# A change to a kernel

A Trainium2 kernel in raw Bass. Each change is traced through the code before it is run; then its result is given, and at the end why.

## The inputs

From the reference program:

~~~python
kernel_name = 'mk_adaln_d2_jaxref_r8_021c7c'
~~~

The reference program's inputs, by name, type and shape:

~~~text
L0_attn_x: float32 [4, 256, 512]
L0_attn_wq: float32 [512, 512]
L0_attn_wk: float32 [512, 128]
L0_attn_wv: float32 [512, 128]
L0_attn_wo: float32 [512, 512]
L0_ffn_gate_w: float32 [16, 512]
L0_ffn_w_gate_up: float32 [16, 256, 512]
L0_ffn_w_down: float32 [16, 512, 128]
L0_ffn_shared_w_gate_up: float32 [1024, 512]
L0_ffn_shared_w_down: float32 [512, 512]
L0_c: float32 [4, 512]
L0_wmod: float32 [512, 3072]
L1_attn_Wq: float32 [4096, 512]
L1_attn_bq: float32 [4096]
L1_attn_Wk: float32 [1024, 512]
L1_attn_bk: float32 [1024]
L1_attn_Wv: float32 [1024, 512]
L1_attn_bv: float32 [1024]
L1_attn_Wo: float32 [512, 4096]
L1_attn_M: float32 [8, 128, 128]
L1_attn_z: float32 [8, 128]
L1_ffn_gate_w: float32 [1376, 512]
L1_ffn_up_w: float32 [1376, 512]
L1_ffn_down_w: float32 [512, 1376]
L1_ffn_gate_scale: float32 []
L1_ffn_up_scale: float32 []
L1_ffn_down_scale: float32 []
L1_c: float32 [4, 512]
L1_wmod: float32 [512, 3072]
~~~

## The kernel

This version passes the check below. Parts that the changes do not touch are left out, as marked.

~~~python
from contextlib import ExitStack
import numpy as np
import concourse.bass as bass
from concourse import mybir
FP = mybir.dt.float32
FR = mybir.dt.float32r
BF = mybir.dt.bfloat16
U32 = mybir.dt.uint32
ALU = mybir.AluOpType
ACT = mybir.ActivationFunctionType
AX = mybir.AxisListType
P = 128
D = 512
KC = D // P
B, S = 4, 256
T = B * S
HALF = T // 2
TH = HALF // P
# ... lines 19 to 24 left out
E = 16
SHARED = 4
# ... lines 27 to 30 left out
UP_W = KC * 2 * P
MZ = KC * P
MZ_W = P + 2
HEAD_W = KC * P + MZ_W + G1 * D
EPS = 1e-5
# ... lines 36 to 42 stand in the diff
_at = 0
for _kind in (FFN0, HEADS, FFN1):
    for _half in range(2):
        SEGMENTS.append((_kind, _half, _at, N_STEPS[_kind]))
        _at += N_STEPS[_kind]
HEAD0 = 2 * N_STEPS[FFN0]
# ... lines 49 to 63 left out
def build(nc, d):
    ctx = ExitStack()
    with ctx:
        def sem(name):
            return ctx.enter_context(nc.semaphore(name))
        def sb(name, shape, dt=FP, where=ctx):
            return where.enter_context(nc.sbuf_tensor(name, shape, dt))
        x = sb("x", [P, T // P, D])
        act_hi = sb("act_hi", [P, KC, T], FR)
        act_lo = sb("act_lo", [P, KC, T], FR)
        wmod = sb("wmod", [P, 2, KC, D])
        xn = sb("xn", [P, TH, D])
        h32 = sb("h32", [P, 2, KC, S])
        ident = sb("ident", [P, P])
# ... lines 78 to 86 left out
        modc = sb("modc", [P, 2, MOD_CH * KC, B])
        sign = sb("sign", [B, D])
        stats = sb("stats", [P, TH, 6])
        mv = sb("mv", [P, TH, 2])
        var_eps = sb("var_eps", [P, TH])
        rstd = sb("rstd", [P, TH])
        mv0 = sb("mv0", [P, T // P, 2])
        rstd0 = sb("rstd0", [P, T // P])
        minus_half = sb("minus_half", [P, TH])
        scales = sb("scales", [P, 3])
        one = sb("one", [P, 1])
        bq = sb("bq", [P, H1])
# ... lines 99 to 106 stand in the diff
        wqkv_hi = sb("wqkv_hi", [P, KC, QKV], FR, early)
        wqkv_lo = sb("wqkv_lo", [P, KC, QKV], FR, early)
        xa_hi = sb("xa_hi", [P, KC, S], FR, early)
        xa_lo = sb("xa_lo", [P, KC, S], FR, early)
        q_parts = sb("q_parts", [P, 2, NH, 4, HD], FR, early)
        k_parts = sb("k_parts", [P, 2, NKV, 4, HD], FR, early)
        v_next = sb("v_next", [P, 2, NKV, HD], FP, early)
        v1 = sb("v1", [P, 2, NKV, VW], FP, early)
        row_max = sb("row_max", [P, 2, REP], FP, early)
        rsum = sb("rsum", [P, 2, 16], FP, early)
        loading = ExitStack()
        wqkv_in = sb("wqkv_in", [P, KC, QKV], FP, loading)
        wo_in = sb("wo_in", [P, KC, D], FP, loading)
        loading.close()
        q_stack = sb("q_stack", [P, 2, PAIRS, P], FR, early)
        k_stack = sb("k_stack", [P, NKV // 2, S], FR, early)
        shifted = sb("shifted", [P, 2, REP, S], FP, early)
        probsT = sb("probsT", [P, 2, 2, REP * P], FP, early)
# ... lines 125 to 130 left out
        inner_hi = sb("inner_hi", [P, 2, HALF], FR)
        inner_lo = sb("inner_lo", [P, 2, HALF], FR)
        share = sb("share", [P, 2, HALF])
        below = sb("below", [P, HALF])
        sig = sb("sig", [P, HALF])
        sig_hi = sb("sig_hi", [P, HALF], FR)
        sig_lo = sb("sig_lo", [P, HALF], FR)
        den = sb("den", [P, 2, 2])
        rden = sb("rden", [P, 2, 2])
        logits = sb("logits", [P, TH, E])
        top8 = sb("top8", [P, TH, 8])
        top_at = sb("top_at", [P, TH, 8], U32)
        top_f = sb("top_f", [P, TH, 2])
        gap = sb("gap", [P, TH])
        e2 = sb("e2", [P, TH])
        w1 = sb("w1", [P, TH])
        w2 = sb("w2", [P, TH])
# ... lines 148 to 153 stand in the diff
        sums = h32[0:VW, 1].rearrange("v k s -> v (k s)").rearrange("v (r q) -> v r q", r=2)
        ps = ctx.enter_context(nc.psum_tensor("ps", [P, 8, 512], FP))
        x_in = [sem(f"x_in{h}") for h in range(2)]
        small_in = sem("small_in")
# ... lines 158 to 160 left out
        wmod_in = [sem(f"wmod_in{r}") for r in range(2)]
        w_arrived = [sem(f"w_arrived{r}") for r in range(2)]
        ones_stored = sem("ones_stored")
        comb_stored = sem("comb_stored")
# ... lines 165 to 171 left out
        mod_mm = sem("mod_mm")
        row_ev = sem("row_ev")
        mod_turned = sem("mod_turned")
        mod_cols = sem("mod_cols")
        gate_row_done = sem("gate_row_done")
        gate_mm = sem("gate_mm")
        gate_ev = sem("gate_ev")
# ... lines 179 to 185 left out
        h32_done = sem("h32_done")
        act_hi_done = sem("act_hi_done")
        act_lo_done = sem("act_lo_done")
        gw_split = sem("gw_split")
# ... lines 190 to 209 left out
        heads_turned = sem("heads_turned")
        heads_hi = sem("heads_hi")
        heads_taken = sem("heads_taken")
        proj_done = sem("proj_done")
# ... lines 214 to 219 stand in the diff
        comb_done = sem("comb_done")
        comb_turned = sem("comb_turned")
        comb_ev = sem("comb_ev")
        group_pair = sem("group_pair")
# ... lines 224 to 249 left out
        def mod_used(at):
            l, q = at // MOD_CH, at % MOD_CH
            return (gate_row_done, 2 * l + (1 if q == 2 else 2)) if q in (2, 5) else \
                (mod_turned, cols_count(l, q) + 1)
        def half_tiles(half):
            return range(half * TH, (half + 1) * TH)
# ... lines 256 to 259 left out
        def chunk_of(a, i):
            kind, _, base, _ = next(s for s in SEGMENTS if s[2] <= a < s[2] + s[3])
            return kind, a - base + 2 * i
        @block.sync
# ... lines 264 to 274 stand in the diff
            sp.dma_start(scales[:], d["scales"].to_broadcast([P, 3])).then_inc(late_in, 16)
# ... lines 276 to 282 stand in the diff
                if a == 0:
                    sp.wait_ge(proj_done, 2)
                if a >= 2:
                    sp.wait_ge(down_lo, a - 1 + 2 * i)
                kind, c = chunk_of(a, i)
                width = HEAD_W if kind == HEADS else FFN_W
                sp.dma_start(w_in[:, a % 2, 0:width], d["chunks"][kind][c]).then_inc(w_arrived[a % 2], 16)
            for _, _, base, n in SEGMENTS:
                steps(sp, base, n, load)
            for h in range(2):
                sp.wait_ge(resid_done, 7 + h)
                sp.dma_start(d["out"][:, h * TH:(h + 1) * TH], x[:, h * TH:(h + 1) * TH]).then_inc(out_stored, 16)
            sp.wait_ge(out_stored, 32)
        @block.gpsimd
        def _(pool):
            g = nc.gpsimd
            g.memset(ident[:], 0.0).then_inc(const_zero, 1)
# ... lines 300 to 313 left out
            def ln_root(n):
# ... lines 315 to 317 left out
                g.tensor_scalar(var_eps[:], var, EPS, 1.0, ALU.add, ALU.mult).then_inc(ln_eps, 1)
                pool.wait_ge(ln_eps, n + 1)
                g.tensor_tensor(root, var_eps[:], minus_half[:], ALU.pow).then_inc(ln_rstd, 1)
            def rest_of_batch(c):
                pool.wait_ge(act_hi_done, c + 1)
                g.tensor_tensor(xa_lo[:], h32[:, 0], xa_hi[:].bitcast(FP), ALU.subtract).then_inc(act_lo_done, 1)
            def rest_of_act(m):
                b = m % B
                pool.wait_ge(act_hi_done, m + 1)
                cols = slice(b * S, (b + 1) * S)
                g.tensor_tensor(act_lo[:, :, cols], h32[:, m % 2], act_hi[:, :, cols].bitcast(FP),
                                ALU.subtract).then_inc(act_lo_done, 1)
            def rest_of_weights(a, i):
                kind = kind_of(a)
                r = a % 2
                if kind == HEADS:
# ... lines 334 to 336 left out
                    g.tensor_tensor(w_in[:, r, q:q + 2 * D], w_in[:, r, q:q + 2 * D],
                                    w_in[:, r, q + 2 * D:q + 4 * D], ALU.add).then_inc(group_pair, 1)
                    pool.wait_ge(group_pair, k + 1 + 2 * i)
                    g.tensor_tensor(w_in[:, r, q:q + D], w_in[:, r, q:q + D],
                                    w_in[:, r, q + D:q + 2 * D], ALU.add).then_inc(group_sum, 1)
# ... lines 342 to 345 left out
                g.tensor_tensor(w_lo[:, r, 0:used], w_in[:, r, 0:used], w_hi[:, r, 0:used].bitcast(FP),
                                ALU.subtract).then_inc(up_lo, 1)
                pool.wait_ge(down_hi, a + 1 + 2 * i)
                g.tensor_tensor(w_lo[:, r, UP_W:UP_W + D], w_in[:, r, down:down + D],
                                w_hi[:, r, UP_W:UP_W + D].bitcast(FP), ALU.subtract).then_inc(down_lo, 1)
# ... lines 351 to 370 left out
        def _(act):
            a_ = nc.scalar
            act.wait_ge(small_in, 2 * 16)
            a_.activation(silu_c[:], cond[:], ACT.Silu).then_inc(silu_c_done, 1)
            def take_row(at):
                act.wait_ge(mod_mm, at + 1)
                if at >= 2:
                    done, count = mod_used(at - 2)
                    act.wait_ge(done, count)
                a_.activation(mod_row[:, at % 2], ps[0:B, MOD_BANK[at], :], ACT.Copy).then_inc(row_ev, 1)
            def split_act(m):
                b = m % B
                act.wait_ge(h32_done, m + 1)
                a_.activation(act_hi[:, :, b * S:(b + 1) * S], h32[:, m % 2], ACT.Copy).then_inc(act_hi_done, 1)
            def split_batch(c):
                act.wait_ge(h32_done, c + 1)
                a_.activation(xa_hi[:], h32[:, 0], ACT.Copy).then_inc(act_hi_done, 1)
            def split_qkv(c, j):
                act.wait_ge(qkv_mm, 2 * c + (j + 1))
                a_.activation(q_parts[:, j, :, 0::2, :], ps[:, 4, :].rearrange("p (h e) -> p h e", e=HD)
                              .unsqueeze(2).to_broadcast([P, NH, 2, HD]), ACT.Copy)
                k = ps[:, 5, 0:P].rearrange("p (g e) -> p g e", e=HD)
                a_.activation(k_parts[:, j, :, 0:2, :], k.unsqueeze(2).to_broadcast([P, NKV, 2, HD]),
                              ACT.Copy).then_inc(qkv_hi_done, 1)
            def take_q(c, iblk):
                act.wait_ge(q_turned, 4 * c + (2 * iblk + 1))
                a_.activation(q_stack[:, iblk, 0:PAIRS // 2, :], ps[:, 4:6, :], ACT.Copy).then_inc(q_ev, 1)
            def take_k(c):
                act.wait_ge(k_turned, c + 1)
                a_.activation(k_stack[:, 0:2, :].rearrange("p g t -> p (g t)"), ps[:, 4, :], ACT.Copy).then_inc(k_ev, 1)
            take_row(0)
            take_row(1)
# ... lines 403 to 420 stand in the diff
                    if n >= 2:
                        act.wait_ge(sums_turned, UNITS * b + (n - 1))
                    a_.activation(sums[:, n % 2], ps[0:VW, 6, :], ACT.Copy).then_inc(sums_ev, 1)
                for n in range(UNITS):
# ... lines 425 to 428 left out
                    a_.activation(probsT[:, n % 2, 0:nj, :], ps[:, 2 * (n % 2):2 * (n % 2) + nj, :], ACT.Exp,
# ... lines 430 to 434 left out
                    for j in range(2):
                        if more and n + 1 == PROJECT[j]:
                            split_qkv(b + 1, j)
# ... lines 438 to 444 left out
                act.wait_ge(heads_turned, b + 1)
                a_.activation(act_hi[:, :, b * S:(b + 1) * S] if isinstance(b, int) else act_hi[:, :, bass.ts(b, S)],
                              ps[:, 4:6, :].rearrange("p c (m s) -> p (c m) s", s=S),
                              ACT.Copy).then_inc(heads_hi, 1)
# ... lines 449 to 454 stand in the diff
                if c == 2:
# ... lines 456 to 470 stand in the diff
                act.wait_ge(w_arrived[r], 16 * (a // 2 + 1) + 16 * i)
                if a >= 2:
                    act.wait_ge(up_done, a - 1 + 2 * i)
                a_.activation(w_hi[:, r, 0:used], w_in[:, r, 0:used], ACT.Copy).then_inc(up_hi, 1)
            def split_down(a, i):
                kind, r = kind_of(a), a % 2
                at = MZ + MZ_W if kind == HEADS else UP_W
                if kind == HEADS:
                    act.wait_ge(group_sum, a - HEAD0 + 1 + 2 * i)
                if a >= 2:
                    act.wait_ge(down_done, a - 1 + 2 * i)
                a_.activation(w_hi[:, r, UP_W:UP_W + D], w_in[:, r, at:at + D], ACT.Copy).then_inc(down_hi, 1)
            def split_inner(a, i):
# ... lines 484 to 499 stand in the diff
                    c = a - half * N_STEPS[FFN0] + 2 * i
                    if a >= 2:
                        act.wait_ge(inner_done, a - 1 + 2 * i)
                    act.dma_start(share[:, r], d["comb"][bass.ds(c, 1), half * HALF:(half + 1) * HALF]
                                  .to_broadcast([P, HALF])).then_inc(share_in[r], 16)
# ... lines 505 to 509 left out
                a_.activation(silu[:, r], ps[:, 2 * r, :], ACT.Silu, scale=gate_scale).then_inc(silu_done, 1)
                act.wait_ge(inner_done, k + 1 + 2 * i)
                split_inner(a, i)
            def head_step(a, i, s):
                r, k = a % 2, a - HEAD0
                if s != 0:
                    act.wait_ge(ret_turned, retrieved_before(a) + 2 * i)
                    act.wait_ge(down_done, a - 2 + 2 * i)
                    a_.activation(inner_hi[:, 1 - r], ps[:, 2 * (1 - r), :], ACT.Copy).then_inc(inner_hi_done, 1)
# ... lines 519 to 521 left out
                a_.activation(silu[:, 0], below[:], ACT.Exp).then_inc(elu_done, 1)
# ... lines 523 to 525 left out
                a_.activation(sig_hi[:], sig[:], ACT.Copy).then_inc(sig_hi_done, 1)
            def retrieved_before(a):
                return a - HEAD0
            def last_retrieved(a):
                act.wait_ge(ret_turned, a - HEAD0 + 1)
                act.wait_ge(down_done, a - 1)
                a_.activation(inner_hi[:, a % 2], ps[:, 2 * (a % 2), :], ACT.Copy).then_inc(inner_hi_done, 1)
            split_up(0, 0)
            split_down(0, 0)
# ... lines 535 to 541 stand in the diff
                    if kind == HEADS:
                        head_step(a, i, s)
                    else:
                        ffn_step(a, i, half, kind == FFN0)
                    if a < LAST_STEP:
# ... lines 547 to 552 stand in the diff
        @block.vector
        def _(dve):
            v = nc.vector
            links = [0]
            def link(ins):
                links[0] += 1
                ins.then_inc(router, 1)
                dve.wait_ge(router, links[0])
            dve.wait_ge(const_ready, 3)
            v.tensor_copy(ident_r[:], ident[:])
            v.tensor_copy(ident_bf[:], ident[:])
            v.tensor_copy(causal_bf[:], causal[:]).then_inc(const_bf, 1)
            def mod_columns(l, q):
                dve.wait_ge(mod_turned, cols_count(l, q) + 1)
                v.tensor_scalar(modc[:, l, q * KC:(q + 1) * KC, :],
                                ps[:, MOD_BANK[MOD_CH * l + q], 0:KC * B].rearrange("p (m b) -> p m b", b=B),
                                1.0 if q in (1, 4) else 0.0, None, ALU.add).then_inc(mod_cols, 1)
            def make_gate(l, w):
                at = MOD_CH * l + (2, 5)[w]
                dve.wait_ge(row_ev, at + 1)
                if l == 1:
                    dve.wait_ge(gate_mm, w + 1)
                row = mod_row[:, at % 2]
                link(v.tensor_scalar(sign[:], row, 0.0, 2.0, ALU.is_ge, ALU.mult))
                gate = gate_row[:, w]
                link(v.scalar_tensor_tensor(gate, sign[:], -1.0, row, ALU.add, ALU.mult))
                link(v.tensor_scalar(gate, gate, 0.25, None, ALU.max))
                v.scalar_tensor_tensor(gate, sign[:], -1.0, gate, ALU.add, ALU.mult).then_inc(gate_row_done, 1)
                dve.wait_ge(gate_row_done, 2 * l + w + 1)
            def norm(n):
                tiles = half_tiles(n % 2)
                if n < 2:
                    dve.wait_ge(x_in[n % 2], 16)
                for j, t in enumerate(tiles):
                    v.bn_stats(stats[:, j, :], x[:, t, :]).then_inc(ln_tmp, 1)
                dve.wait_ge(ln_tmp, TH * (n + 1))
                for j, t in enumerate(tiles):
                    ins = v.bn_aggr(mv0[:, t, :] if n < 2 else mv[:, j, :], stats[:, j, :])
                ins.then_inc(ln_stats, 1)
                dve.wait_ge(ln_stats, n + 1)
                if n < 2:
                    return
                dve.wait_ge(ln_rstd, n + 1)
                for j, t in enumerate(tiles):
                    ins = v.tensor_scalar(xn[:, j, :], x[:, t, :], mv[:, j, 0:1], rstd[:, j:j + 1],
                                          ALU.subtract, ALU.mult)
                ins.then_inc(ln_xn, 1)
# ... lines 600 to 605 left out
            def modulate_batch(c):
# ... lines 607 to 612 left out
                ins.then_inc(h32_done, 1)
            def rest_of_qkv(c, j):
                dve.wait_ge(qkv_hi_done, 2 * c + (j + 1))
                q = ps[:, 4, :].rearrange("p (h e) -> p h e", e=HD)
                v.tensor_tensor(q_parts[:, j, :, 1::2, :], q.unsqueeze(2).to_broadcast([P, NH, 2, HD]),
                                q_parts[:, j, :, 0::2, :].bitcast(FP), ALU.subtract)
                k = ps[:, 5, 0:P].rearrange("p (g e) -> p g e", e=HD)
                v.tensor_tensor(k_parts[:, j, :, 2:4, :], k.unsqueeze(2).to_broadcast([P, NKV, 2, HD]),
                                k_parts[:, j, :, 0:2, :].bitcast(FP), ALU.subtract)
                v.tensor_copy(v_next[:, j], ps[:, 5, P:2 * P].rearrange("p (g e) -> p g e", e=HD)).then_inc(qkv_lo_done, 1)
# ... lines 623 to 632 left out
            def modulate(m, banks):
                ln, b = m // B, m % B
                l, q = ln // 2, 3 * (ln % 2)
                dve.wait_ge(turned, m + 1)
                if m >= 2:
                    dve.wait_ge(act_lo_done, m - 1)
                for k in range(KC):
                    src = ps[:, banks + k // 2, (k % 2) * S:(k % 2 + 1) * S]
                    ins = v.tensor_scalar(h32[:, m % 2, k, :], src, modc[:, l, (q + 1) * KC + k, b:b + 1],
                                          modc[:, l, q * KC + k, b:b + 1], ALU.mult, ALU.add)
                ins.then_inc(h32_done, 1)
            def residual(seq, gate, down_scale, bank):
                for j, t in enumerate(half_tiles(seq % 2)):
                    ins = v.scalar_tensor_tensor(xn[:, j, :], ps[:, bank + j, :], down_scale,
                                                 gate[:, t // 2, :], ALU.mult, ALU.mult)
                ins.then_inc(addend_done, 1)
                dve.wait_ge(addend_done, seq + 1)
                tiles = half_tiles(seq % 2)
                v.tensor_tensor(x[:, tiles[0]:tiles[0] + TH, :], x[:, tiles[0]:tiles[0] + TH, :], xn[:],
                                ALU.add).then_inc(resid_done, 1)
                dve.wait_ge(resid_done, seq + 1)
            norm(0)
            mod_columns(0, 0)
            mod_columns(0, 1)
            dve.wait_ge(mod_cols, 2)
# ... lines 658 to 681 stand in the diff
                    iblk = q // 2
                    dve.wait_ge(sums_turned, UNITS * b + (4 * q + 4))
                    o = ps[:, 7, 0:16 * VW].rearrange("p (h e) -> p h e", e=VW)
# ... lines 685 to 689 left out
                for n in range(UNITS):
# ... lines 691 to 698 left out
                    v.tensor_tensor(shifted[:, r, :, 0:w].rearrange("p (c h) s -> p c h s", c=2), sc,
                                    row_max[:, r, :].rearrange("p (c h) -> p c h", c=2).unsqueeze(3)
                                    .to_broadcast([P, 2, 2, w]), ALU.subtract).then_inc(shift_done, 1)
# ... lines 702 to 709 left out
                    for j in range(2):
                        if more and n == PROJECT[j]:
                            rest_of_qkv(b + 1, j)
# ... lines 713 to 720 left out
                lo = act_lo[:, :, b * S:(b + 1) * S] if isinstance(b, int) else act_lo[:, :, bass.ts(b, S)]
                hi = act_hi[:, :, b * S:(b + 1) * S] if isinstance(b, int) else act_hi[:, :, bass.ts(b, S)]
                v.tensor_tensor(lo, ps[:, 4:6, :].rearrange("p c (m s) -> p (c m) s", s=S),
                                hi.bitcast(FP), ALU.subtract).then_inc(heads_taken, 1)
# ... lines 725 to 748 stand in the diff
                v.tensor_tensor(gap[:], top8[:, :, 1], top8[:, :, 0], ALU.subtract).then_inc(gap_done, 1)
                link(v.tensor_copy(top_f[:], top_at[:, :, 0:2]))
                dve.wait_ge(e2_done, h + 1)
                link(v.tensor_scalar(w2[:], e2[:], 1.0, None, ALU.add))
                link(v.reciprocal(w1[:], w2[:]))
                link(v.tensor_tensor(w2[:], w1[:], e2[:], ALU.mult))
                for j in range(TH):
                    v.tensor_scalar(pick1[:, j, :], iota_e[:], top_f[:, j, 0:1], w1[:, j:j + 1], ALU.is_equal, ALU.mult)
# ... lines 757 to 762 stand in the diff
                    dve.wait_ge(down_done, a - 1 + 2 * i)
            def ffn_step(a, i, layer0):
                r = a % 2
# ... lines 766 to 776 left out
                v.tensor_tensor(inner_lo[:, r], inner[:, r], inner_hi[:, r].bitcast(FP),
                                ALU.subtract).then_inc(inner_lo_done, 1)
            def rest_of_retrieved(a, i):
                rest_of_inner(a, i)
                v.tensor_tensor(inner_lo[:, a % 2], ps[:, 2 * (a % 2), :], inner_hi[:, a % 2].bitcast(FP),
                                ALU.subtract).then_inc(inner_lo_done, 1)
            def head_step(a, i, s):
# ... lines 784 to 790 left out
                v.tensor_scalar(below[:], ps[:, 2 * r, :], bias, 0.0, ALU.add, ALU.min).then_inc(below_done, 1)
                v.tensor_scalar(silu[:, 1], ps[:, 2 * r, :], bias, 0.0, ALU.add, ALU.max).then_inc(above_done, 1)
# ... lines 793 to 796 left out
                v.tensor_tensor(sig[:], silu[:, 0], silu[:, 1], ALU.add).then_inc(sig_done, 1)
                dve.wait_ge(sig_hi_done, k + 1 + 2 * i)
                v.tensor_tensor(sig_lo[:], sig[:], sig_hi[:].bitcast(FP), ALU.subtract).then_inc(sig_lo_done, 1)
                dve.wait_ge(up_done, a + 1 + 2 * i)
                nd = [ps[:, c, 0:2 * MZ_W].rearrange("p (t w) -> p t w", w=MZ_W) for c in (1, 3)]
                for c in range(2):
                    ins = v.tensor_scalar(den[:, c, :], nd[c][:, :, P], DEN_EPS, None, ALU.add)
# ... lines 804 to 806 left out
                dve.wait_ge(rden_done, k + 1 + 2 * i)
                for c in range(2):
                    ins = v.tensor_tensor(inner[:, r, c * S:(c + 1) * S].rearrange("p (t e) -> p t e", t=2),
# ... lines 810 to 817 stand in the diff
                    else:
# ... lines 819 to 824 stand in the diff
                dve.wait_ge(down_done, base + n)
                gate = (gates[:, 1], gates[:, 0], gate1b[:])[kind]
                residual(2 + seg, gate, scales[:, 2:3] if kind == FFN1 else 1.0, 4)
                if seg < 4:
                    norm(4 + seg)
        @block.tensor
        def _(pe):
            t_ = nc.tensor
            def three(out, w, xs, first, last):
                t_.matmul(out, w[0], xs[0], start=first, stop=False)
                t_.matmul(out, w[0], xs[1], start=False, stop=False)
                return t_.matmul(out, w[1], xs[0], start=False, stop=last)
            def modulation(at):
                pe.wait_ge(wmod_in[at % 2], 16 * (at // 2 + 1))
                for k in range(KC):
                    ins = t_.matmul(ps[0:B, MOD_BANK[at], :], silu_c[:, at // MOD_CH, k, :], wmod[:, at % 2, k, :],
                                    start=k == 0, stop=k == KC - 1)
                ins.then_inc(mod_mm, 1)
            def turn_row(at):
                pe.wait_ge(row_ev, at + 1)
                for m in range(KC):
                    c = m * B
                    ins = t_.transpose(ps[:, MOD_BANK[at], c:c + B], mod_row[:, at % 2, m * P:(m + 1) * P],
                                       ident[0:B, 0:B])
                ins.then_inc(mod_turned, 1)
            def gate_rows(c):
                pe.wait_ge(gate_row_done, c + 1)
                if c >= 1:
                    pe.wait_ge(gate_ev, c)
                for b in range(B):
                    ins = t_.matmul(ps[:, b, :], row_of[:, b, :], gate_row[:, c % 2, :], start=True, stop=True)
                ins.then_inc(gate_mm, 1)
# ... lines 857 to 863 left out
            def turn_batch(c):
                pe.wait_ge(xn0_done, c + 1)
                for k in range(KC):
                    for j in range(2):
                        at = (k % 2) * S + j * P
                        ins = t_.transpose(ps[:, 4 + k // 2, at:at + P], xn[:, j, k * P:(k + 1) * P], ident[:])
                ins.then_inc(turned, 1)
            def project(c, j):
                pe.wait_ge(act_lo_done, c + 1)
                if j == 0:
                    pe.wait_ge(h32_done, c + 1)
                else:
                    pe.wait_ge(qkv_lo_done, 2 * c + 1)
                for bank, cols in ((4, slice(0, D)), (5, slice(D, QKV))):
                    for k in range(KC):
                        ins = three(ps[:, bank, 0:cols.stop - cols.start],
                                    (xa_hi[:, k, j * P:(j + 1) * P], xa_lo[:, k, j * P:(j + 1) * P]),
                                    (wqkv_hi[:, k, cols], wqkv_lo[:, k, cols]), k == 0, k == KC - 1)
                ins.then_inc(qkv_mm, 1)
            def stack_q(c, iblk, part):
# ... lines 884 to 890 left out
                for a in range(PAIRS // 2):
                    h = 2 * (part * PAIRS // 2 + a)
                    both = q_parts[:, iblk, h:h + 2, :, :].rearrange("p h a e -> p (h a e)")
                    ins = t_.matmul(ps[:, 4 + a // 4, (a % 4) * P:(a % 4 + 1) * P], both, ident_r[:],
                                    start=True, stop=True)
                ins.then_inc(q_turned, 1)
            def stack_k(c):
                pe.wait_ge(q_ev, 4 * c + 2)
                for a in range(NKV // 2):
                    for j in range(2):
                        both = k_parts[:, j, 2 * a:2 * a + 2, :, :].rearrange("p g a e -> p (g a e)")
                        at = (a % 2) * S + j * P
                        ins = t_.matmul(ps[:, 4 + a // 2, at:at + P], both, ident_r[:], start=True, stop=True)
# ... lines 904 to 906 left out
            modulation(0)
            modulation(1)
            turn_row(0)
# ... lines 910 to 927 stand in the diff
                pe.wait_ge(k_ev, 2 * b + 2)
                pe.wait_ge(q_ev, 4 * b + 2)
                def score(n):
# ... lines 931 to 936 left out
                    rows = slice(STACK * (gr % 2), STACK * (gr % 2 + 1))
                    for h in range(REP):
                        t_.matmul(ps[:, 2 * r + h // 2, (h % 2) * w:(h % 2 + 1) * w],
                                  q_stack[rows, iblk, gr // 2 * REP + h, :], k_stack[rows, gr // 2, 0:w],
                                  start=h % 2 == 0, stop=True, skip_group_check=True)
                    for c in range(2):
                        ins = t_.matmul(ps[:, 2 * r + c, 0:2 * w].rearrange("p (h s) -> p h s", h=2)[:, :, w - P:w],
# ... lines 944 to 1017 left out
            gate_rows(0)
            pe.wait_ge(heads_taken, B + 1)
            pe.wait_ge(wqkv_lo_done, 2)
            for half in range(2):
                if half == 1:
                    pe.wait_ge(gate_ev, 1)
                for j in range(TH):
                    t = half * TH + j
                    for k in range(KC):
                        ins = three(ps[:, 4 * (1 - half) + j, :],
# ... lines 1028 to 1074 stand in the diff
                pe.wait_ge(inner_lo_done, a + 1 + 2 * i)
                if s == 0:
                    pe.wait_ge(resid_done, seg + 2)
                last = s is not None and s == SEGMENTS[seg][3] - 1
                for j in range(TH):
# ... lines 1080 to 1082 left out
            def xs_of(half):
                cols = slice(half * HALF, (half + 1) * HALF)
                return lambda k: (act_hi[:, k, cols], act_lo[:, k, cols])
            def ffn_step(a, i, s, seg, half):
                r, xs = a % 2, xs_of(half)
                pe.wait_ge(up_lo, a + 1 + 2 * i)
                if a >= 2:
                    pe.wait_ge(inner_done_of(a - 2), inner_count(a - 2) + 1 + 2 * i)
# ... lines 1091 to 1098 left out
            def inner_done_of(a):
                return ret_done if kind_of(a) == HEADS else inner_done
            def inner_count(a):
                if kind_of(a) == HEADS:
                    return a - HEAD0
                return ffn_count(a)
# ... lines 1105 to 1110 left out
            def head_step(a, i, s, seg, half):
                r, xs, k_ = a % 2, xs_of(half), a - HEAD0
# ... lines 1113 to 1119 left out
                if s != 0:
                    down(a - 1, i, None if s is None else s - 1, seg)
# ... lines 1122 to 1124 left out
                for j in range(TH):
                    c = (j % 2) * MZ_W
                    ins = three(ps[:, 2 * (j // 2) + 1, c:c + MZ_W],
                                (sig_hi[:, j * P:(j + 1) * P], sig_lo[:, j * P:(j + 1) * P]),
# ... lines 1129 to 1141 stand in the diff
                        pe.wait_ge(ln_xn, m // 2 - 1)
                        if kind == HEADS:
                            pe.wait_ge(ret_done, a - HEAD0 + 1)
# ... lines 1145 to 1150 stand in the diff
                    turn_retrieved(a, 0)
                down(a, 0, n - 1, seg)
def _chunks(w_gate, w_up, w_down):
    gu = np.stack([w_gate, w_up])
# ... lines 1155 to 1158 left out
def kernel(**inputs):
# ... lines 1160 to 1166 left out
    rows = [slice(c * P, (c + 1) * P) for c in range(SHARED)]
# ... lines 1168 to 1197 left out
    d["comb"] = nc.dram_tensor("comb", [SHARED + E, T], FP, kind="Internal").ap()
# ... lines 1199 to 1202 left out
~~~

## The check

Each version is built for the chip and then run in the instruction-level simulator with its race detector on. The run must end, and the outputs must be finite and agree with the reference within bounds. A version can fail by a data race, a semaphore race, a deadlock, NaN or inf, wrong values, a read of memory that it has not written, or a refusal by the build. The simulator fills memory that was never written with NaN and refuses most reads of bytes that still belong to an earlier tile.

## Change 1, to the kernel above

~~~diff
--- before.py
+++ after.py
@@ -36,7 +36,9 @@
 DEN_EPS = 1e-6
 NEG = -1e30
 MOD_CH = 6
-MOD_BANK = (0, 1, 2, 3, 6, 7, 4, 5, 6, 0, 1, 2)
+ROUTE_BANK = (6, 2)
+SHARES_BANK = (6, 0)
+MOD_BANK = (0, 1, 2, 3, 6, 7, 4, 5, 6, 7, 4, 5)
 FFN0, HEADS, FFN1 = range(3)
 N_STEPS = {FFN0: SHARED + E, HEADS: H1, FFN1: (FF + P - 1) // P}
 SEGMENTS = []
@@ -99,8 +101,7 @@
         iota_e = sb("iota_e", [P, E])
         ones_row = sb("ones_row", [SHARED, P])
         gw = sb("gw", [P, KC, E])
-        gw_hi = sb("gw_hi", [P, KC, E], FR)
-        gw_lo = sb("gw_lo", [P, KC, E], FR)
+        gw_parts = sb("gw_parts", [P, KC, 2 * E], FR)
         early = ExitStack()
         wo_hi = sb("wo_hi", [P, KC, D], FR, early)
         wo_lo = sb("wo_lo", [P, KC, D], FR, early)
@@ -148,6 +149,7 @@
         pick1 = sb("pick1", [P, TH, E])
         pick2 = sb("pick2", [P, TH, E])
         combT = sb("combT", [E, HALF])
+        logitsT = sb("logitsT", [2 * E, HALF])
         gate1b = sb("gate1b", [P, B, D])
         gates = sb("gates", [P, 2, B, D])
         heads_out = xn[:, 2:4, :]
@@ -214,6 +216,9 @@
         addend_done = sem("addend_done")
         resid_done = sem("resid_done")
         logits_mm = sem("logits_mm")
+        logits_ev = sem("logits_ev")
+        logits_turned = sem("logits_turned")
+        logits_done = sem("logits_done")
         router = sem("router")
         gap_done = sem("gap_done")
         e2_done = sem("e2_done")
@@ -264,11 +269,14 @@
         def _(sp):
             for l in range(2):
                 sp.dma_start(cond[:, l], d["cond"][l]).then_inc(small_in, 16)
-            for j in range(2):
-                sp.dma_start(wmod[:, j], d["wmod"][0, j]).then_inc(wmod_in[j], 16)
-            for h in range(2):
-                sp.dma_start(x[:, h * TH:(h + 1) * TH], d["x"][:, h * TH:(h + 1) * TH]).then_inc(x_in[h], 16)
+            sp.dma_start(wmod[:, 0], d["wmod"][0, 0]).then_inc(wmod_in[0], 16)
+            sp.dma_start(x[:, 0:TH], d["x"][:, 0:TH]).then_inc(x_in[0], 16)
+            sp.dma_start(wmod[:, 1], d["wmod"][0, 1]).then_inc(wmod_in[1], 16)
             sp.dma_start(wqkv_in[:], d["wqkv"]).then_inc(wqkv_arrived, 16)
+            sp.dma_start(x[:, TH:2 * TH], d["x"][:, TH:2 * TH]).then_inc(x_in[1], 16)
+            for j in range(2, 4):
+                sp.wait_ge(mod_mm, j - 1)
+                sp.dma_start(wmod[:, j % 2], d["wmod"][0, j]).then_inc(wmod_in[j % 2], 16)
             sp.dma_start(wo_in[:], d["wo"]).then_inc(wo_arrived, 16)
             sp.dma_start(gw[:], d["gate_w"]).then_inc(late_in, 16)
             sp.dma_start(bq[:], d["bq"]).then_inc(late_in, 16)
@@ -276,7 +284,7 @@
             sp.wait_ge(ones_ready, 1)
             sp.dma_start(d["comb"][0:SHARED, :].rearrange("s (r t) -> s r t", t=P),
                          ones_row[:].unsqueeze(1).to_broadcast([SHARED, T // P, P])).then_inc(ones_stored, 16)
-            for j in range(2, 2 * MOD_CH):
+            for j in range(4, 2 * MOD_CH):
                 sp.wait_ge(mod_mm, j - 1)
                 sp.dma_start(wmod[:, j % 2], d["wmod"][j // MOD_CH, j % MOD_CH]).then_inc(wmod_in[j % 2], 16)
             def load(a, i, s):
@@ -403,18 +411,20 @@
             act.wait_ge(wqkv_arrived, 16)
             a_.activation(wqkv_hi[:], wqkv_in[:], ACT.Copy).then_inc(wqkv_hi_done, 1)
             split_batch(0)
+            split_qkv(0, 0)
+            take_row(2)
+            split_qkv(0, 1)
+            take_row(3)
             act.wait_ge(wo_arrived, 16)
             a_.activation(wo_hi[:], wo_in[:], ACT.Copy).then_inc(wqkv_hi_done, 1)
-            split_qkv(0, 0)
-            split_qkv(0, 1)
             act.wait_ge(const_ready, 1)
             act.wait_ge(wqkv_lo_done, 2)
             take_q(0, 0)
+            take_row(4)
             take_k(0)
-            for at in range(2, MOD_CH):
-                take_row(at)
             act.wait_ge(late_in, 3 * 16)
-            a_.activation(gw_hi[:], gw[:], ACT.Copy).then_inc(gw_split, 1)
+            a_.activation(gw_parts[:, :, 0:E], gw[:], ACT.Copy).then_inc(gw_split, 1)
+            take_row(5)
             def attend(b, more):
                 def take_sums(n):
                     act.wait_ge(pv_done, UNITS * b + (n + 1))
@@ -449,6 +459,19 @@
             with act.Fori(0, B - 1) as b:
                 attend(b, True)
             attend(B - 1, False)
+            def take_logits(h):
+                act.wait_ge(logits_mm, h + 1)
+                a_.activation(logitsT[:], ps[0:2 * E, ROUTE_BANK[h], :], ACT.Copy).then_inc(logits_ev, 1)
+            def soften(h):
+                act.wait_ge(gap_done, h + 1)
+                a_.activation(e2[:], gap[:], ACT.Exp).then_inc(e2_done, 1)
+            def store_shares(h):
+                act.wait_ge(comb_turned, h + 1)
+                if h == 1:
+                    act.wait_ge(comb_stored, 16)
+                a_.activation(combT[:], ps[0:E, SHARES_BANK[h], :], ACT.Copy).then_inc(comb_ev, 1)
+                act.wait_ge(comb_ev, h + 1)
+                act.dma_start(d["comb"][SHARED:SHARED + E, h * HALF:(h + 1) * HALF], combT[:]).then_inc(comb_stored, 16)
             def gate_rows(c):
                 dst = gate1b[:] if c == 3 else gates[:, c % 2]
                 act.wait_ge(gate_mm, c + 1)
@@ -456,15 +479,18 @@
                     act.wait_ge(resid_done, 2)
                 a_.activation(dst, ps[:, 0:4, :], ACT.Copy).then_inc(gate_ev, 1)
             gate_rows(0)
-            for at in range(MOD_CH, MOD_CH + 3):
-                take_row(at)
             split_act(4)
             split_act(5)
+            for at in range(MOD_CH, MOD_CH + 4):
+                take_row(at)
             gate_rows(1)
-            for at in range(MOD_CH + 3, 2 * MOD_CH):
-                take_row(at)
+            take_logits(0)
+            take_row(MOD_CH + 4)
+            soften(0)
             gate_rows(2)
+            take_row(MOD_CH + 5)
             gate_rows(3)
+            store_shares(0)
             def split_up(a, i):
                 kind, r = kind_of(a), a % 2
                 used = MZ + MZ_W if kind == HEADS else UP_W
@@ -484,16 +510,6 @@
                 if a >= 2:
                     act.wait_ge(down_done, a - 1 + 2 * i)
                 a_.activation(inner_hi[:, a % 2], inner[:, a % 2], ACT.Copy).then_inc(inner_hi_done, 1)
-            def route(h):
-                act.wait_ge(gap_done, h + 1)
-                a_.activation(e2[:], gap[:], ACT.Exp).then_inc(e2_done, 1)
-                act.wait_ge(comb_turned, h + 1)
-                if h == 1:
-                    act.wait_ge(comb_stored, 16)
-                a_.activation(combT[:], ps[0:E, 3, :], ACT.Copy).then_inc(comb_ev, 1)
-                act.wait_ge(comb_ev, h + 1)
-                act.dma_start(d["comb"][SHARED:SHARED + E, h * HALF:(h + 1) * HALF], combT[:]).then_inc(comb_stored, 16)
-                act.wait_ge(comb_stored, 16 * (h + 1))
             def ffn_step(a, i, half, layer0):
                 r = a % 2
                 if layer0:
@@ -535,7 +551,7 @@
             act.wait_ge(ones_stored, 16)
             for seg, (kind, half, base, n) in enumerate(SEGMENTS):
                 if kind == FFN0:
-                    route(half)
+                    act.wait_ge(comb_stored, 16 * (half + 1))
                 def body(a, i, s):
                     if a < LAST_STEP:
                         split_up(a + 1, i)
@@ -547,6 +563,11 @@
                         split_down(a + 1, i)
                     if s in (0, 1) and seg < 5:
                         split_act(6 + 2 * seg + s)
+                    if seg == 0 and s == n - 2:
+                        take_logits(1)
+                        soften(1)
+                    if seg == 0 and s == n - 1:
+                        store_shares(1)
                 steps(act, base, n, body)
                 if kind == HEADS:
                     last_retrieved(base + n - 1)
@@ -658,24 +679,24 @@
             dve.wait_ge(ln_rstd, 1)
             norm_batch(0)
             modulate_batch(0)
-            norm(1)
             dve.wait_ge(wqkv_hi_done, 1)
             v.tensor_tensor(wqkv_lo[:], wqkv_in[:], wqkv_hi[:].bitcast(FP), ALU.subtract).then_inc(wqkv_lo_done, 1)
+            norm(1)
+            rest_of_qkv(0, 0)
+            make_gate(0, 0)
+            rest_of_qkv(0, 1)
             dve.wait_ge(wqkv_hi_done, 2)
             v.tensor_tensor(wo_lo[:], wo_in[:], wo_hi[:].bitcast(FP), ALU.subtract).then_inc(wqkv_lo_done, 1)
-            rest_of_qkv(0, 0)
-            rest_of_qkv(0, 1)
             v.memset(v1[:, :, :, HD:VW], 1.0).then_inc(heads_taken, 1)
             take_v(0)
             dve.wait_ge(wqkv_lo_done, 2)
             take_q(0, 0)
+            mod_columns(0, 3)
             take_k(0)
-            make_gate(0, 0)
-            mod_columns(0, 3)
             mod_columns(0, 4)
             make_gate(0, 1)
             dve.wait_ge(gw_split, 1)
-            v.tensor_tensor(gw_lo[:], gw[:], gw_hi[:].bitcast(FP), ALU.subtract).then_inc(gw_split, 1)
+            v.tensor_tensor(gw_parts[:, :, E:2 * E], gw[:], gw_parts[:, :, 0:E].bitcast(FP), ALU.subtract).then_inc(gw_split, 1)
             dve.wait_ge(ln_rstd, 2)
             def attend(b, more):
                 def normalise(q):
@@ -725,24 +746,12 @@
             with dve.Fori(0, B - 1) as b:
                 attend(b, True)
             attend(B - 1, False)
-            dve.wait_ge(proj_done, 1)
-            dve.wait_ge(gate_ev, 1)
-            residual(0, gates[:, 0], 1.0, 4)
-            norm(2)
-            mod_columns(1, 0)
-            mod_columns(1, 1)
-            modulate(4, 4)
-            modulate(5, 6)
-            make_gate(1, 0)
-            dve.wait_ge(proj_done, 2)
-            residual(1, gates[:, 0], 1.0, 0)
-            norm(3)
-            mod_columns(1, 3)
-            mod_columns(1, 4)
-            make_gate(1, 1)
             def route(h):
-                dve.wait_ge(logits_mm, h + 1)
-                link(v.tensor_copy(logits[:], ps[:, 2, 0:TH * E].rearrange("p (t e) -> p t e", e=E)))
+                dve.wait_ge(logits_turned, h + 1)
+                parts = ps[:, ROUTE_BANK[h] + 1, 0:2 * TH * E].rearrange("p (t a e) -> p t a e", a=2, e=E)
+                link(v.tensor_copy(logits[:], parts[:, :, 0, :]))
+                v.tensor_tensor(logits[:], logits[:], parts[:, :, 1, :], ALU.add).then_inc(logits_done, 1)
+                dve.wait_ge(logits_done, h + 1)
                 for j in range(TH):
                     link(v.max(top8[:, j, :], logits[:, j, :]))
                     link(v.max_index(top_at[:, j, :], top8[:, j, :], logits[:, j, :]))
@@ -757,6 +766,22 @@
                     ins = v.tensor_scalar(pick2[:, j, :], iota_e[:], top_f[:, j, 1:2], w2[:, j:j + 1], ALU.is_equal, ALU.mult)
                 link(ins)
                 v.tensor_tensor(pick1[:], pick1[:], pick2[:], ALU.add).then_inc(comb_done, 1)
+            dve.wait_ge(proj_done, 1)
+            dve.wait_ge(gate_ev, 1)
+            residual(0, gates[:, 0], 1.0, 4)
+            norm(2)
+            modulate(4, 4)
+            modulate(5, 6)
+            dve.wait_ge(proj_done, 2)
+            residual(1, gates[:, 0], 1.0, 0)
+            norm(3)
+            mod_columns(1, 0)
+            mod_columns(1, 1)
+            make_gate(1, 0)
+            route(0)
+            mod_columns(1, 3)
+            mod_columns(1, 4)
+            make_gate(1, 1)
             def rest_of_inner(a, i):
                 dve.wait_ge(inner_hi_done, a + 1 + 2 * i)
                 if a >= 2:
@@ -810,8 +835,6 @@
                                           nd[c][:, :, 0:P], rden[:, c, :].unsqueeze(2).to_broadcast([P, 2, P]), ALU.mult)
                 ins.then_inc(ret_done, 1)
             for seg, (kind, half, base, n) in enumerate(SEGMENTS):
-                if kind == FFN0:
-                    route(half)
                 def body(a, i, s):
                     if kind == HEADS:
                         head_step(a, i, s)
@@ -819,6 +842,8 @@
                         ffn_step(a, i, kind == FFN0)
                     if s in (0, 1) and seg < 5:
                         modulate(6 + 2 * seg + s, 2 * ((a + 1) % 2))
+                    if seg == 0 and s == n - 2:
+                        route(1)
                 steps(dve, base, n, body)
                 if kind == HEADS:
                     rest_of_retrieved(base + n - 1, 0)
@@ -910,18 +935,18 @@
             turn_row(1)
             turn_batch(0)
             pe.wait_ge(const_bf, 1)
-            modulation(2)
             pe.wait_ge(wqkv_lo_done, 1)
             project(0, 0)
+            modulation(2)
+            project(0, 1)
             modulation(3)
-            project(0, 1)
             stack_q(0, 0, 0)
+            turn_row(3)
             stack_q(0, 0, 1)
+            modulation(4)
             stack_k(0)
-            modulation(4)
+            turn_row(4)
             modulation(5)
-            turn_row(3)
-            turn_row(4)
             pe.wait_ge(mod_cols, 4)
             pe.wait_ge(row_ev, 6)
             def attend(b, more):
@@ -1028,47 +1053,49 @@
                                     (act_hi[:, k, t * P:(t + 1) * P], act_lo[:, k, t * P:(t + 1) * P]),
                                     (wo_hi[:, k, :], wo_lo[:, k, :]), k == 0, k == KC - 1)
                 ins.then_inc(proj_done, 1)
-            pe.wait_ge(addend_done, 1)
-            for at in range(MOD_CH, MOD_CH + 3):
-                if at == MOD_CH + 2:
-                    turn_row(MOD_CH)
-                    turn_row(MOD_CH + 1)
-                modulation(at)
-            pe.wait_ge(mod_cols, 6)
-            pe.wait_ge(row_ev, MOD_CH + 3)
             for m in (4, 5):
                 pe.wait_ge(ln_xn, 1)
                 turn(m, 4 + 2 * (m % 2))
-            pe.wait_ge(resid_done, 2)
+            for at, freed in ((0, 5), (1, 5), (2, 6), (3, 6)):
+                pe.wait_ge(h32_done, freed)
+                modulation(MOD_CH + at)
+                if at == 2:
+                    turn_row(MOD_CH)
+                    turn_row(MOD_CH + 1)
+            pe.wait_ge(addend_done, 2)
             gate_rows(1)
-            pe.wait_ge(gate_ev, 2)
-            for at in range(MOD_CH + 3, 2 * MOD_CH):
-                modulation(at)
-            turn_row(MOD_CH + 3)
-            turn_row(MOD_CH + 4)
-            pe.wait_ge(mod_cols, 8)
-            pe.wait_ge(row_ev, 2 * MOD_CH)
-            gate_rows(2)
-            gate_rows(3)
-            pe.wait_ge(gate_ev, 4)
-            pe.wait_ge(h32_done, 6)
-            def route(h):
-                if h == 0:
-                    pe.wait_ge(resid_done, 2)
-                    pe.wait_ge(gw_split, 2)
+            def route(h, bank, turned_bank):
                 pe.wait_ge(act_lo_done, 6 + 2 * h)
+                cols = slice(h * HALF, (h + 1) * HALF)
+                for k in range(KC):
+                    for q, xa in enumerate((act_hi, act_lo)):
+                        ins = t_.matmul(ps[0:2 * E, bank, :], gw_parts[:, k, :], xa[:, k, cols],
+                                        start=(k, q) == (0, 0), stop=(k, q) == (KC - 1, 1))
+                ins.then_inc(logits_mm, 1)
+                pe.wait_ge(logits_ev, h + 1)
                 for j in range(TH):
-                    t = h * TH + j
-                    for k in range(KC):
-                        for q, (xa, wa) in enumerate(((act_hi, gw_hi), (act_hi, gw_lo), (act_lo, gw_hi), (act_lo, gw_lo))):
-                            ins = t_.matmul(ps[:, 2, j * E:(j + 1) * E], xa[:, k, t * P:(t + 1) * P], wa[:, k, :],
-                                            start=(k, q) == (0, 0), stop=(k, q) == (KC - 1, 3))
-                ins.then_inc(logits_mm, 1)
+                    ins = t_.transpose(ps[:, turned_bank, 2 * j * E:2 * (j + 1) * E], logitsT[:, j * P:(j + 1) * P],
+                                       ident[0:2 * E, 0:2 * E])
+                ins.then_inc(logits_turned, 1)
+            def turn_shares(h, bank):
                 pe.wait_ge(comb_done, h + 1)
                 for j in range(TH):
-                    ins = t_.transpose(ps[0:E, 3, j * P:(j + 1) * P], pick1[:, j, :], ident[:])
+                    ins = t_.transpose(ps[0:E, bank, j * P:(j + 1) * P], pick1[:, j, :], ident[:])
                 ins.then_inc(comb_turned, 1)
-                pe.wait_ge(comb_ev, h + 1)
+            pe.wait_ge(row_ev, MOD_CH + 4)
+            pe.wait_ge(gw_split, 2)
+            route(0, ROUTE_BANK[0], ROUTE_BANK[0] + 1)
+            pe.wait_ge(mod_cols, 6)
+            modulation(MOD_CH + 4)
+            turn_row(MOD_CH + 3)
+            gate_rows(2)
+            modulation(MOD_CH + 5)
+            turn_row(MOD_CH + 4)
+            gate_rows(3)
+            turn_shares(0, SHARES_BANK[0])
+            pe.wait_ge(gate_ev, 4)
+            pe.wait_ge(mod_cols, 8)
+            pe.wait_ge(comb_ev, 1)
             def down(a, i, s, seg):
                 r = a % 2
                 pe.wait_ge(down_lo, a + 1 + 2 * i)
@@ -1129,13 +1156,15 @@
                                 (w_hi[:, r, MZ:MZ + MZ_W], w_lo[:, r, MZ:MZ + MZ_W]), True, True)
                 ins.then_inc(up_done, 1)
             for seg, (kind, half, base, n) in enumerate(SEGMENTS):
-                if kind == FFN0:
-                    route(half)
                 pe.wait_ge(act_lo_done, 6 + 2 * seg)
                 def body(a, i, s):
                     s_at = a - base
                     if s_at in (1, 2) and seg < 5:
                         pe.wait_ge(h32_done, 6 + 2 * seg + s_at)
+                    if seg == 0 and s == n - 1:
+                        pe.wait_ge(logits_done, 2)
+                    if seg == 1 and s == 0:
+                        pe.wait_ge(comb_ev, 2)
                     (head_step if kind == HEADS else ffn_step)(a, i, s, seg, half)
                     if s in (0, 1) and seg < 5:
                         m = 6 + 2 * seg + s
@@ -1145,6 +1174,12 @@
                         elif a >= 1:
                             pe.wait_ge(inner_done_of(a - 1), inner_count(a - 1) + 1)
                         turn(m, 2 * ((a + 1) % 2))
+                    if seg == 0 and s in (n - 2, n - 1):
+                        pe.wait_ge(inner_done_of(a - 1), inner_count(a - 1) + 1)
+                        if s == n - 2:
+                            route(1, ROUTE_BANK[1], ROUTE_BANK[1] + 1)
+                        else:
+                            turn_shares(1, SHARES_BANK[1])
                 steps(pe, base, n, body)
                 a = base + n - 1
                 if kind == HEADS:
~~~

### Trace

1. Hunks in order.
   - Constants: adds `ROUTE_BANK = (6, 2)` and `SHARES_BANK = (6, 0)`. `MOD_BANK` becomes (0,1,2,3,6,7,4,5,6,7,4,5).
   - Buffers: `gw_hi`/`gw_lo` become `gw_parts` [P,4,32]; `logitsT` [32,512] is added.
   - Semaphores: `logits_ev`, `logits_turned`, `logits_done`.
   - SP: reorders the loads; `wmod` 2 and 3 load earlier.
   - ACT prologue: `take_row` 2 to 5 are interleaved; the split goes to `gw_parts`.
   - ACT after attention: `take_logits`, `soften`, `store_shares`; rows 6 to 11 are reordered; the old `route` is removed.
   - ACT segments: wait on `comb_stored`; routing of half 1 at steps n-2 and n-1 of segment 0.
   - DVE prologue: reordered; `gw_parts` low half.
   - DVE after attention: new `route`, with `route(0)` between `make_gate(1, 0)` and `mod_columns(1, 3)`; `route(1)` at s == n-2.
   - PE prologue: interleaved modulation.
   - PE after attention: turns of m = 4, 5 come first, then modulation 6 to 9, `route`, rows 9 to 11, `turn_shares`.
   - PE segments: banks 2, 3 and 0 are borrowed near the end of segment 0.

2. SP loads. Load j waits `mod_mm` j-1, so `wmod[:, j % 2]` was last read by modulation j-2. For j=2 the wait is 1, for j=3 it is 2, for j=11 it is 10. Each slot's next DMA is issued only after the earlier one was consumed, so the counts on `wmod_in[r]` stay unambiguous. Closed.

3. Prologue: is there a cycle? PE runs `project(0,0)`, `modulation(2)`, `project(0,1)`, `modulation(3)`. ACT runs `split_qkv(0,0)`, row 2 (`mod_mm` 3, `mod_turned` 1), `split_qkv(0,1)`, row 3 (`mod_mm` 4, `mod_turned` 2). DVE runs `rest_of_qkv(0,0)`, `make_gate(0,0)` (`row_ev` 3), `rest_of_qkv(0,1)`. `project(0,1)` needs `qkv_lo_done` 1, given before the gate. Row 4 needs `gate_row_done` 1 and `mod_mm` 5. PE reaches `modulation(4)` after the second query stack, and ACT's `take_q(0, 0)` precedes row 4. `turn_row(4)` waits `row_ev` 5, which ACT gives before `take_k(0)`. DVE's `mod_columns(0, 3)` needs `turn_row(3)`, issued between the two query stacks. The opening waits of `stack_q` are left out, but nothing printed closes a cycle.

4. Prologue banks. Modulation 2 to 5 use 2, 3, 6, 7 while projections and stacks use 4 and 5. `turn_row(3)` rewrites bank 3 after `row_ev` 4, and `turn_row(4)` rewrites bank 6 after `row_ev` 5. PE waits `mod_cols` 4 and `row_ev` 6 before attention. Disjoint or ordered.

5. `gw_parts`: ACT writes columns 0:16, then DVE writes 16:32 after `gw_split` 1, and PE waits `gw_split` 2. Stationary [128,32] and moving [128,512], both float32r, give [32,512] fp32, one full bank. The transpose of `logitsT` [32,128] with a 32x32 identity gives [128,32] at columns 32j. DVE's view (t 4, a 2, e 16) covers 128 columns and matches. The add has one PSUM input, which VectorE may take. The shapes hold.

6. After attention on PE. `turn(4,4)` and `turn(5,6)` wait `ln_xn` 1, which DVE gives after residual 0 has read banks 4 to 7. Modulation 6 and 7 (banks 4, 5) wait `h32_done` 5; modulation 8 and 9 (banks 6, 7) wait 6. `turn_row` 6 and 7 rewrite banks 4 and 5 after `row_ev` 7 and 8. `gate_rows(1)` waits `addend_done` 2, so residual 1 has read banks 0 to 3. These orders hold.

7. Bank 6 and 7 use by `route(0, ROUTE_BANK[0], ROUTE_BANK[0] + 1)`. Before it stands `pe.wait_ge(row_ev, MOD_CH + 4)`, value 10, so ACT has read rows 8 and 9 from banks 6 and 7. The matmuls write bank 6, ACT copies it, and PE waits `logits_ev` 1. The transposes then write bank 7, columns 0:128, and raise `logits_turned` to 1. The only reader of those columns is DVE's `route(0)`: `link(v.tensor_copy(logits[:], parts[:, :, 0, :]))`, then the add of `parts[:, :, 1, :]`, which raises `logits_done` to 1.

8. What does PE write next in bank 7? After `route(0)` it runs:
   - `pe.wait_ge(mod_cols, 6)`
   - `modulation(MOD_CH + 4)`, index 10, bank 4
   - `turn_row(MOD_CH + 3)`, index 9, and `MOD_BANK[9]` is 7.

   `turn_row(9)` therefore transposes into `ps[:, 7, 0:16]`, inside the columns that hold tile 0's high-part logits.

9. Is that write ordered after DVE's read? `turn_row` is printed whole; its one wait is `row_ev` 10, already met. `modulation(10)` waits `wmod_in[0]` 96, whose DMA waits `mod_mm` 9; neither involves DVE's logits read. `mod_cols` 6 comes from `mod_columns(1, 1)`, which DVE runs before `make_gate(1, 0)` and `route(0)`, so it says nothing about the read. PE's only wait on `logits_done` is for 2, at the last step of segment 0. ACT's `gap_done` wait in `soften(0)` follows the read, but it reaches PE no earlier than in `gate_rows(3)`, after `turn_row(9)`. Nothing closes this question.

10. Effect. PE's transpose write and DVE's read touch the same bytes of bank 7 with no happens-before edge. The Trainium skill's PSUM page says a TensorE write and a VectorE read on the same bank and quadrant at once collide, and that access must be guarded by bank. The `modulation(10)` matmuls may give DVE time to finish, but that is timing, not order. If DVE is late, tile 0's first 16 logits columns become modulation values.

11. Rest of the block: is there a deadlock? DVE `route(0)` needs `e2_done` 1. ACT first takes row 10, needing `mod_mm` 11 and `gate_row_done` 3; both come without `route(0)` finishing. `gate_rows(2)` needs `gate_ev` 2 and `gate_row_done` 3. Row 11 needs `mod_turned` 7, given by `turn_row(9)`. `make_gate(1,1)` then meets `row_ev` 12, and `gate_rows(3)` meets `gate_row_done` 4. No cycle. `turn_shares(0, 6)` writes bank 6 after `logits_ev` 1. Fine.

12. Segment 0, n=20. At a=18 PE waits for step 17's inner product, then uses banks 2 and 3. At a=19 it waits `logits_done` 2 before its up step takes banks 2 and 3. `turn_shares(1, 0)` follows step 18's `inner_done`, and segment 1's first step waits `comb_ev` 2 before bank 0. DVE's `route(1)` follows its step 18, so `inner_done` for 18 is already out. This half has the bank guard that half 0 lacks.

13. Weighing. The one fault found is the write of `turn_row(9)` into bank 7 against DVE's reads of the turned logits. It is unordered on every schedule, though the values may still come out right. No earlier deadlock or build refusal shows in the printed lines. The forecast is a data race reported on PSUM bank 7.

Verdict before the run: it fails with a data race (chance of passing: 9 in 100).

### Result

The version failed with a data race.

~~~text
PsumBankConflict: PSUM bank conflict (core 0): DVE READ(ps) and the earlier PE WRITE(ps) both use PSUM bank 7, partitions 0-31, and nothing orders them: the earlier instruction is PE instruction #1740 and engine DVE is only synchronized with PE instructions through #1732.
Prior Instruction I-4272 :  PE Matmult out=[dt.float32@ps_set+3596:[[4096, 128], [1, 4]]] in=[dt.float32@ident_set:[[128, 4], [1, 4]], dt.float32@mod_row_set+896:[[1024, 4], [1, 128]]] start_tensor_calc=True stop_tensor_calc=True is_transpose=True tile_size=(32, 128) tile_position=(0, 0)  update:S[mod_turned]++1
Current Instruction I-2209 : DVE TensorCopy wait:S[logits_turned]>=1 out=[dt.float32@logits_set:[[64, 128], [1, 64]]] in=[dt.float32@ps_set+3584:[[4096, 128], [32, 4], [1, 16]]]  update:S[router]++1
~~~

## Trying a fix

Steps 8 and 9 found this fault. PE #1740 is the last transpose of `turn_row(MOD_CH + 3)`, at ps+3596, bank 7; the DVE TensorCopy reads from ps+3584 after `logits_turned` 1, synchronized with PE only through #1732. PE needs `logits_done` 1 before that turn.

~~~diff
--- before.py
+++ after.py
@@ -1088,4 +1088,5 @@
             pe.wait_ge(mod_cols, 6)
             modulation(MOD_CH + 4)
+            pe.wait_ge(logits_done, 1)
             turn_row(MOD_CH + 3)
             gate_rows(2)
~~~

`logits_done` rises with the add that makes DVE's second read of bank 7, and the copy before it is linked, so both reads precede the turn. DVE reaches that add without `turn_row(9)`: it needs row 8, `gate_mm` 1 and `logits_turned` 1, all issued earlier. The second increment follows `logits_turned` 2, later on PE, so the count is safe. The main risk is a hidden fault in the borrowed banks at steps 18 and 19, or in left-out lines. Chance of passing: 84 in 100.

The patched version passed the check.

The run confirms that PE's wait for `logits_done` 1 removes the reported conflict and that no deadlock or second fault shows in the simulator; the patched version was not run on a chip. The patch cures the fault, since that count rises after both of DVE's bank 7 reads. It gives up the overlap of `turn_row(MOD_CH + 3)` and later PE work with those reads.

## Why change 1 failed

The deciding rule is that accesses of two engines to one PSUM bank and quadrant must be ordered; it comes from the Trainium skill's PSUM page and from the message. Before the change, row 9 used bank 0, and the logits came later in bank 2, after PE had waited for `row_ev` 12 and `gate_ev` 4.

A chip can be harmed: `PSUM_COLLISION`, or wrong logits (not run).

The trace in hindsight. The forecast was right. Steps 8 and 9 decided it: row 9's bank against columns 0:128 of bank 7, then the waits between. Recounting gives the same values: `wmod_in[0]` 96, its DMA behind `mod_mm` 9, `mod_turned` 7 for row 11, `gate_row_done` 3 for row 10. On step 10's doubt about timing, the message lists the PE write as the earlier access, so in the simulated run the matmuls in between did not give DVE time to finish its reads. Step 3 rested on left-out opening waits of `stack_q`, and said so; the patched version, which leaves that prologue as it is, shows no deadlock in the simulator. The half 1 ordering of step 12 also passed there unchanged, with the turned logits in bank 3. The trace named no second fault, and the run showed none.

To carry over. When a change moves a result into a PSUM bank that a table such as `MOD_BANK` also hands out, list every later PE writer of that bank and find, for each, a wait that follows the other engine's last read. A wait on a semaphore that the reader raises before that read does not count.
